# A change to a kernel

A Trainium2 kernel in Tile. Each change is traced through the code before it is run; then its result is given, and at the end why.

## The inputs

From the reference program:

~~~python
kernel_name = 'mk_xattn_ffn_d1_seqx_r4_3b9cda'
~~~

The reference program's inputs, by name, type and shape:

~~~text
x: float32 [8, 256, 512]
ctx_2048: float32 [8, 256, 512]
mask_Bx1x2048_fk1: float32 [8, 1, 512]
L0_xattn_Wq: float32 [256, 256]
L0_xattn_bq: float32 [256]
L0_xattn_Wk: float32 [256, 256]
L0_xattn_bk: float32 [256]
L0_xattn_Wv: float32 [256, 256]
L0_xattn_bv: float32 [256]
L0_ffn_router_w: float32 [8, 512]
L0_ffn_shared_gate: float32 [352, 512]
L0_ffn_shared_up: float32 [352, 512]
L0_ffn_shared_down: float32 [512, 352]
L0_ffn_w_gate: float32 [8, 352, 512]
L0_ffn_w_up: float32 [8, 352, 512]
L0_ffn_w_down: float32 [8, 512, 352]
~~~

## The kernel

This version passes the check below. Parts that the changes do not touch are left out, as marked.

~~~python
from collections import deque
from contextlib import ExitStack
import concourse.bass as bass
import concourse.tile as tile
from concourse import mybir
from concourse.masks import make_identity, make_upper_triangular
from concourse._compat import with_exitstack
F32 = mybir.dt.float32
BF16 = mybir.dt.bfloat16
I32 = mybir.dt.int32
AF = mybir.ActivationFunctionType
ALU = mybir.AluOpType
AX = mybir.AxisListType
PSUM = bass.MemoryType.PSUM
P = 128
B, C, T = 8, 256, 512
HEADS, HD = 16, 16
E, I = 8, 352
NKC = T // P
ICH = [(0, 128), (128, 128), (256, 96)]
ECH = [(0, 128), (128, 128), (I - 128, 128)]
BIG = 1.0e6
EPS = 1e-5
NG = 4
NSTEP = 4
NB = B - 1
NS = 2 * B
ROWS = NS * P
NOWHERE = 2 * ROWS
NT = 2 * NS + E - 1
SURE = 2 * 2 * NB - (E - 1)
SIZES = (SURE, NT - SURE)
# ... lines 33 to 38 stand in the diff
    ctx: ExitStack,
    tc: tile.TileContext,
    x: bass.AP,
    src: bass.AP,
    mask: bass.AP,
    Wq: bass.AP,
    bq: bass.AP,
    Wk: bass.AP,
    bk: bass.AP,
    Wv: bass.AP,
    bv: bass.AP,
    router_w: bass.AP,
    shared_gate: bass.AP,
    shared_up: bass.AP,
    shared_down: bass.AP,
    w_gate: bass.AP,
    w_up: bass.AP,
    w_down: bass.AP,
    out: bass.AP,
):
    nc = tc.nc
    ctx.enter_context(tc.manual_schedule())
    def pool(name, bufs, **kw):
        return ctx.enter_context(tc.tile_pool(name=name, bufs=bufs, **kw))
    const = pool("const", 1)
    wts = pool("wts", 1)
    one = pool("one", 1)
    two = pool("two", 2)
    three = pool("three", 3)
    four = pool("four", 4)
    five = pool("five", 5)
    six = pool("six", 6)
    ten = pool("ten", 10)
    dram = pool("dram", 1, space=bass.MemoryType.DRAM)
    ps_s = pool("ps_s", 1, space=PSUM)
    ps_av = pool("ps_av", 1, space=PSUM)
    ps_m = pool("ps_m", 2, space=PSUM)
    ring = deque([1, 2, 0])
    ENDING = [False]
    def bank(shape, dt, name, own=False):
        ring.rotate(-1)
        i = 0 if own else ring[-1]
        if i == 0:
            return ps_m.tile(shape, dt, tag="long", name=name, bufs=1)
        if i in (3, 4):
            return ps_s.tile(shape, dt, tag=f"s{i - 2}", name=name)
        if i == 5:
            return ps_av.tile(shape, dt, tag="av", name=name)
        return ps_m.tile(shape, dt, tag="mm", name=name)
    turn = [0]
    def evacuate(dst, ps):
        turn[0] ^= 1
        if turn[0]:
            nc.vector.tensor_copy(dst, ps)
        else:
            nc.scalar.copy(dst, ps)
    BESIDE = [False]
    def multiply(ps, weights, moving, **flags):
        m = weights.shape[-1]
        step = 32 if BESIDE[0] else P
        for j in range(0, m, step):
            cols = slice(j, min(j + step, m))
            nc.tensor.matmul(ps[cols], weights[:, cols], moving, **flags)
    S = {}
    def load_batch(b):
        mb = one.tile([P, T], F32, tag="mb", name=f"mb{b}")
        nc.sync.dma_start(out=mb, in_=mask[b, 0].partition_broadcast(P))
        ct = one.tile([P, 2, T], F32, tag="ctx", name=f"ctx{b}")
        nc.sync.dma_start(out=ct, in_=src[b].rearrange("(h p) t -> p h t", p=P))
        S[b].update({"mb": mb, "ctx": ct})
    def load_x(b):
        xt = three.tile([P, 2, T], F32, tag="x", name=f"x{b}")
        nc.sync.dma_start(out=xt, in_=x[b].rearrange("(h p) t -> p h t", p=P))
        S[b] = {"x": xt}
    def load_square(W, queue=nc.scalar):
        nat = five.tile([P, 2, C], F32, tag="acc", name="wnat")
        queue.dma_start(out=nat, in_=W.rearrange("(o p) c -> p o c", p=P))
        return nat
    S[0] = {
        "x": three.tile([P, 2, T], F32, tag="x", name="x0"),
# ... lines 119 to 148 left out
    identb = const.tile([P, P], BF16, name="identb")
    before = const.tile([P, P], BF16, name="before")
# ... lines 151 to 156 left out
    wrap = const.tile([P, B * E - 1], F32, name="wrap")
    pack = const.tile([P, PACK3 + PACK8], F32, name="pack")
    so_far = const.tile([P, B, E], F32, name="so_far")
    place0 = const.tile([P, 2, 2], F32, name="place0")
    twice = const.tile([P, P], BF16, name="twice")
    HZ = []
    for i in range(2):
        HZ.append(const.tile([P, I], BF16, name=f"hz{i}"))
    bvb = const.tile([P, C], F32, name="bvb")
    NM = []
    for i in range(2):
        nm = const.tile([P, 32], F32, name=f"nm{i}")
        NM.append(nm)
# ... lines 170 to 172 left out
    zs = dram.tile([2 * ROWS, T], BF16, name="zs")
    ACC = [[dram.tile([P, T], F32, name=f"accd{b}_{tt}") for tt in range(2)] for b in range(NB - 1)]
    scattered, FETCHED, LATE_ROWS, PICKED = {}, [], [], []
    def scatter(to, rows, what, **bounds):
        i = nc.gpsimd.indirect_dma_start(
            to[:, :], bass.IndirectOffsetOnAxis(ap=rows, axis=0), what, None, **bounds
        ).ins
        for j in FETCHED if to is xs else ():
            tc.declare_no_dep(i, j, reason="these tiles hold rows of other batches alone")
        if to is xs and FETCHED:
            LATE_ROWS.append(i)
        for j in PICKED if to is zs else ():
            tc.declare_no_dep(i, j, reason="tiles from here on hold no rows of these tokens")
        before = scattered.setdefault(to.name, [])
        for j in before:
            tc.declare_no_dep(i, j, reason="a row that is written twice gets the same values")
        before.append(i)
    terms = const.tile([P, 2, 2, NG // 2], F32, name="terms")
    def row_terms():
        nc.vector.memset(terms, 0.0)
        for a in range(2):
# ... lines 194 to 196 left out
            nc.vector.tensor_scalar(beta[:, 0, a : a + 1], R0, -BIG, None, ALU.mult)
            nc.vector.tensor_add(beta[:, 1, a : a + 1], R0, R1)
            for R, big in ((R1, -BIG), (R0, BIG)):
                nc.vector.scalar_tensor_tensor(
                    terms[:, 0, a], R.to_broadcast([P, 2]), big, terms[:, 0, a], ALU.mult, ALU.add
# ... lines 202 to 204 left out
    def bias_terms():
# ... lines 206 to 208 left out
        def spread_out():
            for side in range(2):
                for a in range(2):
                    nc.vector.scalar_tensor_tensor(
                        alpha[:, side, a], pt[:, side], mine[:, a : a + 1], terms[:, side, a], ALU.mult, ALU.add
# ... lines 214 to 234 left out
    def weight_thunks():
        def up_rows(W, dst, ic):
            i0, n = ICH[ic]
# ... lines 238 to 245 left out
        def down_rows(W, dst, hc):
            nat = five.tile([P, I], F32, tag="acc", name="wnat")
            nc.sync.dma_start(out=nat, in_=W[hc * P : (hc + 1) * P, :])
            def go():
                pt = ps_m.tile([P, 3, P], F32, tag="mm", name="pt")
                for ic, (i0, n) in enumerate(ICH):
                    nc.tensor.transpose(pt[:n, ic, :], nat[:, i0 : i0 + n], ident)
# ... lines 253 to 256 left out
        def of(gate, up, down, gu, d):
            for m, W in ((0, gate), (1, up)):
                for ic in range(3):
                    yield lambda W=W, m=m, ic=ic: up_rows(W, gu[:, m], ic)
            for hc in range(NKC):
                yield lambda hc=hc: down_rows(down, d, hc)
        todo = list(of(shared_gate, shared_up, shared_down, sguT, sdT))
        ahead = deque()
        def one_more():
            while todo and len(ahead) < 4:
                ahead.append(todo.pop(0)())
# ... lines 268 to 291 left out
    def normal(out, row, stats, engine):
        mv, rs = stats
        off = four.tile([P, 1], F32, tag="off", name="off")
        engine.tensor_scalar(off, mv[:, 0:1], rs, -1.0, ALU.mult, ALU.mult)
        engine.tensor_scalar(out, row, rs, off, ALU.mult, ALU.add)
    def mask_context(b, engine=nc.gpsimd):
# ... lines 298 to 310 left out
    def project_v(b, sc):
# ... lines 312 to 321 left out
        def rows():
            for a in range(2):
                nc.vector.scalar_tensor_tensor(
                    V[:, sc, :, :, 2 * a, :].rearrange("p c j d -> p (c j) d"),
                    by_side(bvb)[:, a], mcol[:, b * 4 + sc : b * 4 + sc + 1], by_side(ps)[:, a],
                    ALU.mult, ALU.add,
                )
        return product, rows
    def whole_v(b, sc):
        product, rows = project_v(b, sc)
        for kc in range(2):
            product(kc)
        rows()
    QK = {}
    EXTRA = {}
    def extra_rows(G, side, engine, which=(0, 1)):
        b, g = divmod(G, NG)
        if True:
            for a in which:
# ... lines 341 to 344 left out
                else:
                    engine.tensor_scalar(t, S[b]["mb"], at, be, ALU.mult, ALU.add)
                EXTRA[G + a, side] = t
    def project_qk(G, side):
# ... lines 349 to 356 left out
        def rows(a):
            t = four.tile([P, T], F32, tag="qk"[side], name=f"{'qk'[side]}{G + a}")
            nc.vector.scalar_tensor_tensor(
                t, ps, mine[:, a : a + 1], EXTRA.pop((G + a, side)), ALU.mult, ALU.add
            )
            QK.setdefault(G + a, [None, None])[side] = t
        return product, rows
    nm_first = three.tile([P, NSTEP, P], F32, tag="e", name="nm_first")
    def row_max(G, tci, half, tag="s1", later=False):
        q, k = QK[G]
        ps = ps_s.tile([P, 2, T], F32, tag=tag, name=tag)
        for jj in range(2):
            r = slice(32 * (2 * half + jj), 32 * (2 * half + jj) + 32)
            nc.tensor.matmul(ps[:, jj, :], q[r, tci * P : (tci + 1) * P], k[r, :], start=True, stop=True)
        if G:
            c0 = 8 * half + tci
            to = NM[G % 2][:, c0 : c0 + 5 : 4]
        else:
            c0 = 64 * half + HD + 2
# ... lines 376 to 400 left out
    def exp_scores(G, sc, half, tag="s2"):
# ... lines 402 to 405 left out
        for jj in range(2):
            r = slice(32 * (2 * half + jj), 32 * (2 * half + jj) + 32)
            nc.tensor.matmul(ps[:, jj, :], k[r, sc * P : (sc + 1) * P], q[r, :], start=True, stop=True)
        home = SPARE.get((G, sc, half))
# ... lines 410 to 417 left out
        ET[G, sc][half] = e
# ... lines 419 to 453 left out
    def residual(b, tt, engine=nc.gpsimd):
# ... lines 455 to 461 left out
    def token_norm(b, tt, engine=nc.gpsimd):
# ... lines 463 to 473 left out
    def turn_tokens(b, tt):
# ... lines 475 to 484 left out
        if b == B - 1:
            round_tokens(b, tt, nc.vector)
    def round_tokens(b, tt, engine=nc.gpsimd):
# ... lines 488 to 493 left out
    def route(b, tts=(0, 1), rows_first=False):
# ... lines 495 to 538 left out
        def left():
            nc.vector.scalar_tensor_tensor(sm("left"), t[0], -2.0, t["w"], ALU.mult, ALU.add)
# ... lines 541 to 544 left out
        def parts():
            t["part"] = part = one.tile([P, 2, n, E], F32, tag=f"r{n}_part", name="part")
            nc.vector.scalar_tensor_tensor(part, both, 0.5, of_choice(t["comb16"]), ALU.mult, ALU.mult)
# ... lines 548 to 567 left out
        def rows():
# ... lines 569 to 587 left out
        of = lambda f, i: lambda: f(i)
        pick = lambda i: [of(best, i), of(hit, i), of(ranked, i)]
        chain = [
            logits, largest, shift, total, share_of, weights, *pick(0),
            of(first, 0), of(only, 0), left, *pick(1), of(first, 1), of(only, 1),
        ]
        places = [count, counted, rows, place]
# ... lines 595 to 617 left out
    def expert_map(part):
        n = NB + part
# ... lines 620 to 624 left out
        def sm(nm, k=B):
# ... lines 626 to 629 left out
        def ceiling():
            nc.vector.tensor_scalar(sm("to", B + 1)[:, 1 : n + 1], t["c"][:, :n], P / 2 - 0.5, ROUND, ALU.add, ALU.add)
        def tiles():
            to = t["to"][:, 1 : n + 1]
            nc.vector.tensor_scalar(to, to, ROUND, 1.0 / P, ALU.subtract, ALU.mult)
        def floor():
            nc.vector.tensor_scalar(sm("f", 1)[:, 0], t["c"][:, n - 1], P / 2 - 0.5, ROUND, ALU.subtract, ALU.add)
        def whole():
            f = t["f"][:, 0]
            nc.vector.tensor_scalar(f, f, ROUND, 1.0 / P, ALU.subtract, ALU.mult)
# ... lines 640 to 644 left out
            nc.vector.tensor_copy(t["to"][:, 0], M["done"])
        def fresh():
            nc.vector.tensor_sub(sm("d")[:, :n], t["to"][:, 1 : n + 1], t["to"][:, :n])
        def upto_each():
            t["part"] = three.tile([P, B, E, E], F32, tag="extra", name="part")
# ... lines 650 to 659 left out
        def shifts():
            g = sm("c")[:, :n]
            nc.vector.scalar_tensor_tensor(g, every(base0), 1.0 / P, t["to"][:, 1 : n + 1], ALU.mult, ALU.add)
# ... lines 663 to 685 left out
        def packed():
            t["rhs"] = rhs = one.tile([P, PACK3 + PACK8], BF16, tag="m_rhs", name="rhs")
            nc.vector.tensor_scalar(rhs[:, :PACK3], pack[:, :PACK3], t["r"][:, :1], None, ALU.mult)
            nc.vector.tensor_scalar(rhs[:, PACK3:], pack[:, PACK3:], t["r"][:, 1:], None, ALU.mult)
# ... lines 690 to 697 left out
        def counted(x):
            nc.vector.tensor_scalar(x, x, float(SURE), None, ALU.min)
# ... lines 700 to 704 left out
        def covered():
# ... lines 706 to 710 left out
        first = [held, ceiling, tiles] + ([floor, whole, limited] if part == 0 else [begun, limited])
        if part == 0:
            split = [lambda: (not_taken(), taken(), covered(), done())]
# ... lines 714 to 720 left out
    def expert_tiles():
        XT, HT = {}, {}
        AHEAD = 3
        ROW, NAMED, EIGHT, WHO = ([], []), ([], []), ([], []), {}
        of_part = lambda t: (1, t - SURE) if t >= SURE else (0, t)
        def fetch(t):
# ... lines 727 to 733 left out
            loads = [nc.sync.dma_start_transpose(out=XT[t], in_=xs[bass.ds(row, P), :T]).ins]
            WHO[t] = ten.tile([P, 4], BF16, tag="who", name="who")
            queue = nc.sync
            if NAMED[part] and t % 2:
                queue, row = nc.scalar, row_in(NAMED[part], i)
            loads.append(queue.dma_start(out=WHO[t], in_=xs[bass.ds(row, P), T : T + 4]).ins)
            if part == 0:
                for i in loads:
                    for j in LATE_ROWS:
                        tc.declare_no_dep(i, j, reason="this tile holds rows of other batches alone")
# ... lines 744 to 754 left out
        def numbers(what, n, engine, top):
            why = "experts and rows are bounded where they are counted"
# ... lines 757 to 760 left out
            return v
        def experts(part):
            EIGHT[part].extend(numbers(M["e", part], (SIZES[part] + 7) // 8, mybir.EngineType.PE, 8**8 - 1))
        def weights_of(t, W, n, at):
            per, cols = W
            if (t, per) not in FIRST:
                find(t, per)
            return cols[:, bass.ds(FIRST[t, per] + at, n)]
        def find(t, per):
            part, i = of_part(t)
            v, i = EIGHT[part][i // 8], i % 8
            first = nc.tensor.to_reg(((v // 8**i) % 8 if i else v % 8) * per)
            FIRST[t, per] = nc.tensor.snap(
                first, min_val=0, max_val=(E - 1) * per, guaranteed_mod_val=0, out_of_modulus=per
            )
        def gate_up_of(t):
            xT = XT.pop(t)
            pg = bank([P, I], F32, "eg")
            pu = bank([P, I], F32, "eu")
            for m, ps in ((0, pg), (1, pu)):
                for kc in range(NKC):
                    if (m, kc) == (1, NKC - 1) and 0 < t:
                        find(t - 1, DN[0])
                    nc.tensor.matmul(
                        ps, xT[:, kc, :], weights_of(t, GU, I, (m * NKC + kc) * I),
                        start=(kc == 0), stop=(kc == NKC - 1),
                    )
            th = two.tile([P, I], F32, tag="th", name="eth")
            nc.scalar.activation(th, pg, AF.Tanh, scale=0.5)
            nc.vector.scalar_tensor_tensor(HZ[t % 2], th, 1.0, pu, ALU.add, ALU.mult)
            fetch(t + AHEAD)
        def turn_h(t):
            ps = bank([P, 3, P], BF16, "pht")
            for ic, (i0, n) in enumerate(ECH):
                nc.tensor.transpose(ps[:, ic, :], HZ[t % 2][:, i0 : i0 + n], identb)
            HT[t] = two.tile([P, 3, P], BF16, tag="hT", name="hT")
            evacuate(HT[t], ps)
        def down_of(t):
            ht = HT.pop(t)
            ps = bank([P, T], F32, "ey")
            for ic in range(3):
                nc.tensor.matmul(ps, ht[:, ic, :], weights_of(t, DN, T, ic * T), start=(ic == 0), stop=(ic == 2))
            who = WHO.pop(t)
            y = late("mb", 2)[:, t % 6, :] if t % 6 < 2 else late("xm")[:, t % 6 - 2, :]
            nc.scalar.activation(y, ps, AF.Copy, scale=who[:, 2:4].bitcast(F32))
            scatter(zs, who[:, :2].bitcast(I32), y, bounds_check=2 * ROWS - 1, oob_is_err=False)
        def stream(first, end):
            todo = []
            for t in range(first, end + 2):
                if t < end:
                    todo.append((1.3, lambda t=t: gate_up_of(t)))
                if first + 2 <= t:
                    todo.append((0.7, lambda t=t: down_of(t - 2)))
                if first + 1 <= t <= end:
                    todo.append((0.2, lambda t=t: turn_h(t - 1)))
            return todo
        return lambda: [fetch(t) for t in range(AHEAD)], named, experts, stream(0, NT)
    def give_back():
        halves = [(b, tt) for b in range(B) for tt in range(2)][:NS]
        room = deque(
            [four.tile([P, T], F32, tag=tag, name="again") for tag in "qk" for _ in range(3)]
        )
        for _ in range(3):
            e = three.tile([P, 2, T], F32, tag="e", name="again2")
            room.extend(e[:, i, :] for i in range(2))
        byrow = zs.rearrange("(r c) t -> r c t", c=2)
        Z = []
        def rooms(pool, tag, n, tiles=1):
            for _ in range(tiles):
                z = pool.tile([P, n, 2, T], BF16, tag=tag, name="z_" + tag)
                Z.extend(z[:, j] for j in range(n))
        def all_rooms():
            rooms(two, "V", 3, 2)
            rooms(three, "extra", 1, 3)
            rooms(two, "xT", 2)
            rooms(three, "x", 2, 2)
            rooms(five, "acc", 1)
        def again(b, tt):
            S[b]["acc", tt] = a = room.popleft()
            nc.gpsimd.dma_start(out=a, in_=ACC[b][tt])
# ... lines 841 to 847 stand in the diff
            for c in range(2):
                nc.vector.tensor_add(a, a, Z[n][:, c, :])
        def store(n, queue):
            b, tt = halves[n]
            queue.dma_start(out=out[b, tt * P : (tt + 1) * P, :], in_=S[b]["acc", tt])
        return (
            deque(lambda of=of: again(*of) for of in halves[: 2 * (NB - 1)]),
            results, add, store, lambda n, c: Z[n][:, c, :],
        )
    def shared_units(b, own):
        s, t = S[b], {}
        n = ICH[2][1]
        more = E if b < B - 1 else 0
        def product(ps, m, ic, more=0):
            i0, n = ICH[ic]
            return [
                lambda kc=kc: multiply(
                    ps, sguT[:, m, kc, i0 : i0 + n + more], s["xT"][:, kc, :], start=(kc == 0), stop=(kc == NKC - 1)
                )
                for kc in range(NKC)
            ]
        def gate():
            th = two.tile([P, 2, C], F32, tag="th", name="th")
            nc.scalar.activation(th, t[0], AF.Tanh, scale=0.5)
            t["th"] = th
        def first(ic=slice(0, 2)):
            nc.vector.scalar_tensor_tensor(t["h"][:, ic, :], t["th"][:, ic, :], 1.0, t[1][:, ic, :], ALU.add, ALU.mult)
        def rest(m):
            if m == 0:
                t["h"] = one.tile([P, 3, C], F32, tag="hs", name="h")
                t["gu"] = bank([P, 2, C], F32, "pgu", own)
                return product(t["gu"][:n, m, :], m, 2)
            return product(t["gu"][: n + more, m, :], m, 2, more)
        def last():
            th = two.tile([P, C], F32, tag="th", name="th")
            nc.scalar.activation(th[:n, :], t["gu"][:n, 0, :], AF.Tanh, scale=0.5)
            nc.vector.scalar_tensor_tensor(t["h"][:n, 2, :], th[:n, :], 1.0, t["gu"][:n, 1, :], ALU.add, ALU.mult)
            if more:
                s["logT"] = logT = one.tile([E, C], F32, tag="logT", name="logT")
                nc.scalar.copy(logT, t["gu"][n : n + E, 1, :])
        def part(m, ic):
            if ic == 0:
                t[m] = bank([P, 2, C], F32, "pg" if m == 0 else "pu", own)
            return product(t[m][:, ic, :], m, ic)
        def fine(begin, end=None):
            todo = []
            def go(kc):
                if kc == 0:
                    todo.extend(begin())
                todo[kc]()
                if kc == NKC - 1 and end:
                    end()
# ... lines 900 to 906 stand in the diff
                    t["y"] = bank([P, T], F32, "psy", b != NB - 1)
# ... lines 908 to 914 stand in the diff
                return
            halfway = own and tt == 1 and b < NB - 1
            if half == 1 and (ic == 2 or ic == 1 and halfway):
                acc = s["acc", tt]
                if halfway:
                    cols = slice((ic - 1) * T // 2, ic * T // 2)
                else:
                    cols = slice(0, T)
                nc.vector.scalar_tensor_tensor(acc[:, cols], t["y"][:, cols], 0.5, acc[:, cols], ALU.mult, ALU.add)
                if ic == 2 and b < NB - 1:
                    nc.sync.dma_start(out=ACC[b][tt], in_=acc)
            elif ic == 2 and half is None:
                acc = s["acc", tt]
                nc.vector.scalar_tensor_tensor(acc, t["y"], 0.5, acc, ALU.mult, ALU.add)
                if b < NB - 1:
                    nc.sync.dma_start(out=ACC[b][tt], in_=acc)
        def final(tt):
            acc, y = s["acc", tt], t["y", tt]
            for c in range(2):
                nc.tensor.matmul(y, twice, own_results(2 * b + tt, c), start=False, stop=(c == 1))
            for i, queue in enumerate((nc.sync, nc.scalar)):
                cols = slice(i * T // 2, (i + 1) * T // 2)
                nc.vector.scalar_tensor_tensor(acc[:, cols], y[:, cols], 0.5, acc[:, cols], ALU.mult, ALU.add)
                queue.dma_start(out=out[b, tt * P : (tt + 1) * P, cols], in_=acc[:, cols])
        units = (
            fine(lambda: rest(0)) + fine(lambda: rest(1), last)
            + fine(lambda: part(0, 0)) + fine(lambda: part(0, 1), gate)
            + fine(lambda: part(1, 0)) + fine(lambda: part(1, 1), (lambda: first(1)) if own else first)
            + (
# ... lines 944 to 950 stand in the diff
    last = B * NG
    LEAD = 2
    STEPS = 8 * NG
    SHARED = [
        (10, 1), (11, 3), *((n, 1) for n in range(12, 25)), (25, 2), (26, 1), *((n, 1) for n in range(29, 32)),
        *((STEPS + n, 1) for n in range(5)), (STEPS + 5, 2), (STEPS + 6, 1), (STEPS + 7, 3), (STEPS + 8, 1),
        (STEPS + 9, 1),
    ]
    SOONER = [(n, 1 + n % 2 * 2) for n in range(10, 22)]
    FIRST_ROWS = [
# ... lines 961 to 967 stand in the diff
        *((STEPS + n, 1) for n in range(12, 16)),
    ]
    def spread(plan, items, at):
        items = [go[1] if isinstance(go, tuple) else go for go in items]
        for n, count in at:
            while len(plan) <= n:
                plan.append([])
            for _ in range(count):
                plan[n].append(items.pop(0))
        assert not items
    def busy(n, into=None):
        for _ in range(n):
            nc.tensor.transpose(into or idle, ident, ident)
    idle = ps_av.tile([P, P], F32, tag="av", name="idle")
    def square(nat, dst, scale, *where):
        pt = turn_square(nat, *where).rearrange("p k (c o) -> p k c o", c=2)
        if scale == 1.0:
            nc.scalar.copy(dst, pt)
        else:
            nc.scalar.mul(dst, pt, scale)
    s0 = S[0]
    s0["xm"] = one.tile([P, 2, T], F32, tag="xm", name="xm0")
    def shifted(i):
        mv, rs = s0["stats", i]
        nc.vector.scalar_tensor_tensor(
            s0["xm"][:, i, :], s0["x"][:, i, :], mv[:, 0:1], s0["mb"], ALU.subtract, ALU.mult
        )
    def scaled(i):
        nc.scalar.mul(s0["xm"][:, i, :], s0["xm"][:, i, :], s0["stats", i][1])
    row_terms()
    busy(9)
    spread_out = bias_terms()
    ps = ps_m.tile([P, T], F32, tag="mm", name="psm")
    nc.tensor.matmul(ps, top, mrow, start=True, stop=True)
    nc.scalar.copy(s0["mb"], ps)
    start_stats(0, 0)
    spread_out()
    shifted(0)
    extra_rows(0, 0, nc.scalar, (0,))
    busy(2)
    square(wq_nat, WqT, 0.25, ps_s, "s2")
    start_stats(0, 1)
    scaled(0)
    shifted(1)
    busy(3)
    square(wk_nat, WkT, 1.0, ps_s, "s1")
    extra_rows(0, 1, nc.scalar, (0,))
    busy(6)
    nc.vector.tensor_scalar(s0["xm"][:, 1, :], s0["xm"][:, 1, :], s0["stats", 1][1], None, ALU.mult)
    mask_context(0, nc.vector)
    q_part, q_rows = project_qk(0, 0)
    k_part, k_rows = project_qk(0, 1)
    q_part(0)
    busy(2)
    q_part(1)
    q_rows(0)
    for kc in range(2):
        k_part(kc)
    k_rows(0)
    extra_rows(0, 0, nc.scalar, (1,))
    extra_rows(0, 1, nc.scalar, (1,))
    wv = turn_square(wv_nat, ps_s, "s2")
    busy(5)
    nc.scalar.copy(WvT, wv)
    q_rows(1)
    k_rows(1)
    for nm in (nm_first, *NM):
        nc.gpsimd.memset(nm, 0.0)
    for e in range(E):
        nc.gpsimd.memset(rank[:, e : e + 1], float(E - e))
    nc.gpsimd.tensor_copy(identb, ident)
    make_upper_triangular(nc, before, 1.0, diag=False)
    nc.gpsimd.memset(onesb, 1.0)
    nc.gpsimd.memset(upto, 0.0)
    for e in range(E):
        nc.gpsimd.memset(base0[:, e : e + 1], float(ROWS * e))
        nc.gpsimd.memset(upto[:, e, : e + 1], 1.0)
    for i in range(8):
        nc.gpsimd.memset(eights[:, i : i + 1], float(8**i))
    for i in range(3):
        nc.gpsimd.memset(thirds[:, i : i + 1], float(P**i))
    nc.gpsimd.iota(spot, [[SURE, 2]], channel_multiplier=1, allow_small_or_imprecise_dtypes=True)
# ... lines 1050 to 1052 left out
    mnat = five.tile([B * 4, P], F32, tag="acc", name="mnat")
    nc.sync.dma_start(out=mnat, in_=mask.rearrange("b o (c p) -> (b o c) p", p=P))
    mcol = const.tile([P, B * 4], F32, name="mcol")
    mturn = const.tile([P, B * BLOCKS], F32, name="mturn")
# ... lines 1057 to 1062 left out
    for r in range(8):
# ... lines 1064 to 1068 left out
        if r == 0:
            pt = ps_m.tile([P, B * 4], F32, tag="long", name="pt", bufs=1)
            nc.tensor.transpose(pt, mnat, ident[: B * 4, : B * 4])
# ... lines 1072 to 1094 left out
            in_=blank.rearrange("p (o t) -> p o t", o=1).to_broadcast([P, r1 - r0, WIDE]),
        )
    clears = [(1.0, lambda i=i: clear(i)) for i in range(E * PIECES)]
    FFN = {
        0: {4: residual, 6: token_stats, 7: token_norm, 9: turn_tokens, 14: round_tokens},
        2: {6: residual, 7: token_stats, 8: token_norm, 9: turn_tokens, 10: round_tokens},
    }
    LAST_FFN = {3: residual, 5: token_stats}
    LATER, NEWV = {}, {}
    SPARE.update({(last - 2, 3, 0): "x", (last - 1, 1, 0): "x", (last - 1, 3, 0): "V"})
    V_AT = {
        21: [(0, 0), (0, 1), (0, 2)], 23: [(1, 0), (1, 1)], 24: [(1, 2)],
        27: [(2, 0), (2, 1), (2, 2), (3, 0)], 28: [(3, 1), (3, 2)],
    }
    later = []
    extra_rows(2, 0, nc.gpsimd)
    project = {}
    def project_pair(G):
        at = 8 * (G - 2)
        sides = {}
        def put(n, go):
            project.setdefault(at + n, []).append(go)
        def part(n, side, kc):
            def go():
                if kc == 0:
                    sides[side] = project_qk(G, side)
                sides[side][0](kc)
            put(n, go)
        def rows(n, side, a):
            put(n, lambda: sides[side][1](a))
        extra = lambda n, side: put(n, lambda: extra_rows(G, side, nc.gpsimd))
        def whole(side, places):
            for kc, n in enumerate(places[:2]):
                part(n, side, kc)
            for a, n in enumerate(places[2:]):
                rows(n, side, a)
        if G == 2:
            whole(0, (1, 1, 1, 2))
            extra(1, 1)
            whole(1, (3, 3, 3, 4))
        elif G % 4 == 2:
            extra(-5, 0)
            whole(0, (-3, -1, -1, 0))
            extra(1, 1)
            whole(1, (1, 3, 3, 8))
        else:
            extra(-5, 1)
            whole(1, (-3, -1, -1, 0))
            extra(1, 0)
            whole(0, (1, 3, 3, 4))
    for G in range(2, last, 2):
        project_pair(G)
    for b in range(B):
        plan = later + [[] for _ in range(STEPS - len(later))]
        if b == 0:
            spread(plan, clears, [(n, 1) for n in range(8, 45) if n % 8 != 4])
            spread(plan, weights, [(11, 1), (13, 1), (15, 1), (27, 1), (29, 1), (31, 1)])
        if 1 <= b <= 4:
            for n in range(6):
                plan[5 * n + 1].append(casts.pop(0))
        if 2 <= b <= 5:
            for n in range(6):
                plan[(9, 12, 16, 20, 25, 28)[n]].append(turns.pop(0))
        if b == 1:
            plan[14].append(packing)
        if b == NB - 1:
            for n in range(4):
                plan[4 * n + 18].append(lambda n=n: nc.gpsimd.memset(dT[: 3 * P - I, 2 * n : 2 * n + 2, 2], 0.0))
        if 0 < b < B - 1:
            spread(plan, route(b - 1), ROUTE)
            units, early = shared_units(b - 1, True)
            spread(plan, units, SHARED)
            plan[28].append(early)
        elif b == B - 1:
            units, early = shared_units(b - 1, True)
            spread(plan, units[:24], SOONER)
            plan[20].append(early)
            units = units[24:]
            first_rows = route(b - 1, rows_first=True)
            row_map, numbers_of, covered = expert_map(0)
# ... lines 1175 to 1181 stand in the diff
            plan[29] += [lambda: divide(last - 2), lambda: experts(0)]
            plan[26] += [lambda: token_norm(b, 0, nc.vector)]
        later = plan[STEPS:]
        plan = plan[:STEPS]
        for g in range(NG):
            G = NG * b + g
            for h in range(8):
                st, half = divmod(h, 2)
                short = G == 0 and h < 6
                R = 8 * (G + 1) + h + LEAD - short
                if (G or h) and R // 8 < last:
                    row_max(R // 8, (R % 8) // 2, R % 2)
                largest = take_max(G + 1) if h == 7 - LEAD and G + 1 < last and not short else None
                final = R // 8 >= last
                if not final:
                    exp_scores(G, st, half if short else 1 - half)
                elif half == 0:
                    exp_scores(G, st, 1, "s1")
                    exp_scores(G, st, 0, "s2")
                if 0 < b and 8 * g + h == (17 if b < B - 1 else 15):
                    plan[8 * g + h].pop(0)()
                if G == 0 and h == 0:
                    row_max(1, 0, 1)
                BESIDE[0] = half == 0 and (st > 0 or G > 0)
                if half == 0 and st > 0:
                    attend(G, st - 1)
                if G > 0 and h == 0:
                    attend(G - 1, NSTEP - 1)
                if largest:
                    largest()
                if G > 0:
                    pb, pg = divmod(G - 1, NG)
                    if h == 1:
                        turn_sums(G - 1)
                    if h == 2 and G < last - 1:
                        divide(G - 1)
                    if b == pb == B - 1 and pg == 1:
                        if h in LAST_FFN:
                            LAST_FFN[h](pb, 0)
                    elif pg % 2 == 1 and h == 3:
                        for n, do in FFN[g].items():
                            LATER[8 * G + n] = (lambda do=do, pb=pb, tt=pg // 2: do(pb, tt)), do
                    if LATER.get(8 * G + h, (0, turn_tokens))[1] is not turn_tokens:
                        LATER.pop(8 * G + h)[0]()
                n = 8 * g + h
                if b + 2 < B:
                    if n == 24:
                        load_x(b + 2)
                    elif n == 30:
                        start_stats(b + 2, 1)
                if b + 1 < B:
                    if n == (4 if b else 8):
                        load_batch(b + 1)
                    elif n == 7 and b:
                        start_stats(b + 1, 0)
                    elif n == (8 if b else 10):
                        mask_context(b + 1)
                    elif n == 9 or n == 11:
                        start_norm(b + 1, n // 11)
                    elif n in V_AT:
                        for sc, kc in V_AT[n]:
                            if kc == 0:
                                NEWV[sc] = project_v(b + 1, sc)
                            if kc < 2:
                                NEWV[sc][0](kc)
                            else:
                                NEWV.pop(sc)[1]()
                if b == 0 and n == 2:
                    load_x(1)
                elif b == 0 and n in (7, 8):
                    start_stats(1, n - 7)
                if b == 0 and g == 0 and h in (0, 5, 7):
                    whole_v(0, (0, 5, 7).index(h) + 1)
                for go in project.pop(8 * G + h, ()):
                    go()
                for go in plan[8 * g + h]:
                    go()
                if 8 * G + h in LATER:
                    LATER.pop(8 * G + h)[0]()
                if G == 0 and h == 5:
                    row_max(1, 3, 1)
                    take_max(1)()
                    busy(3, ps_m.tile([P, P], F32, tag="long", name="idle", bufs=1))
    BESIDE[0] = False
    tiles, units = deque(tiles), deque(units)
    def some(todo, n):
        for _ in range(min(n, len(todo))):
            go = todo.popleft()
            (go[1] if isinstance(go, tuple) else go)()
    attend(last - 1, NSTEP - 1)
    turn_sums(last - 1)
    ring.extend([3, 4, 5])
    ENDING[0] = True
    some(units, 6)
    named(0)
    some(tiles, 1)
    divide(last - 1)
    some(tiles, 2)
    some(units, len(units))
    again, results, add, store, own_results = give_back()
    AT = {
        2: [lambda: turn_tokens(B - 1, 0), lambda: residual(B - 1, 1, nc.vector)],
        3: [lambda: token_stats(B - 1, 1)],
        4: [lambda: token_norm(B - 1, 1, nc.vector)],
# ... lines 1286 to 1298 stand in the diff
        some(tiles, 3)
        for go in AT.get(n, ()):
            go()
        some(short, PARTS.get(n, 0))
        if again and (n < 9 or n > 20 and n % 2 == 0):
            again.popleft()()
        if 33 <= n < 36:
            results(at_hand, nc.scalar)
            at_hand += 1
        elif n >= 36:
            for _ in range(3):
                results(at_hand, nc.sync)
                at_hand += 1
        if n >= 35:
            if n > 35:
                store(added - 1, nc.gpsimd)
            add(added)
            added += 1
# ... lines 1317 to 1323 stand in the diff
    some(fill, 2)
    some(tiles, 1)
    while at_hand < NS:
# ... lines 1327 to 1342 stand in the diff
    "L0_ffn_router_w", "L0_ffn_shared_gate", "L0_ffn_shared_up", "L0_ffn_shared_down",
    "L0_ffn_w_gate", "L0_ffn_w_up", "L0_ffn_w_down",
]
_OUTS = [((B, C, T), "float32")]
def kernel(**inputs):
    import numpy as _np
    import concourse.bacc as _bacc
    import concourse.tile as _tile
    from concourse import mybir as _mybir
    from concourse.bass_utils import run_bass_kernel_spmd as _run
    nc = _bacc.Bacc("TRN2", target_bir_lowering=False, num_devices=1)
    arrays, args = {}, []
    for name in _INS:
        a = _np.ascontiguousarray(inputs[name])
        arrays[f"in_{name}_dram"] = a
        args.append(nc.dram_tensor(f"in_{name}_dram", a.shape, _mybir.dt.from_np(a.dtype), kind="ExternalInput").ap())
    for i, (shape, dtype) in enumerate(_OUTS):
        dt = _mybir.dt.from_np(_np.dtype(dtype))
        args.append(nc.dram_tensor(f"out_{i}_dram", shape, dt, kind="ExternalOutput").ap())
    with _tile.TileContext(nc) as tc:
        xattn_ffn_kernel(tc, *args)
    r = _run(nc, [arrays], core_ids=[0])
    got = tuple(r.results[0][f"out_{i}_dram"] for i in range(len(_OUTS)))
    return got[0]
~~~

## The check

Each version is built for the chip and then run in the instruction-level simulator with its race detector on. The run must end, and the outputs must be finite and agree with the reference within bounds. A version can fail by a data race, a semaphore race, a deadlock, NaN or inf, wrong values, a read of memory that it has not written, or a refusal by the build. The simulator fills memory that was never written with NaN and refuses most reads of bytes that still belong to an earlier tile. Tile gives a tile its slot at its first write; tiles of one tag take their slots in the order in which the code first writes them, while other ready work may be reordered; a deadlock over slots is found when the kernel is built. The race detector takes semaphore waits and drains, with what follows from them, as order. Queue order serves between TensorE's matmuls and transposes, except in the row-tile case below; on another engine it does not order a compute instruction's write after an earlier compute instruction's read, whatever the distance. It also counts as data races, when nothing orders them, two engines on one PSUM bank and 32-partition quadrant, reads included; two matmuls from different row tiles of one tiling mode into one bank and quadrant; and two Pool instructions in which different Q7 cores both read or both write the same 16 partitions, the cores being counted from each operand's start partition. A wait on an engine's compute instruction covers its earlier compute instructions. Most reads of SBUF or PSUM bytes last written under another tensor's name are refused, padding included.

## Change 1, to the kernel above

~~~diff
--- before.py
+++ after.py
@@ -33,6 +33,7 @@
 STARTS = (0, SURE)
 PACK3, PACK8 = (max(SIZES) + 2) // 3, (max(SIZES) + 7) // 8
 ROUND = 1.5 * 2**23 * P
+SETTLED = [SURE + max(E, 2 * (2 * b + 2) - SURE + E - 1) for b in range(B)]
 WIDE = T + 32
 @with_exitstack
 def xattn_ffn_kernel(
@@ -841,7 +842,13 @@
         def results(n, queue):
             if not Z:
                 all_rooms()
-            PICKED.append(queue.dma_start(out=Z[n], in_=byrow[n * P : (n + 1) * P]).ins)
+            assert len(scattered[zs.name]) >= SETTLED[n // 2]
+            load = queue.dma_start(out=Z[n], in_=byrow[n * P : (n + 1) * P]).ins
+            for j in scattered[zs.name][SETTLED[n // 2] :]:
+                tc.declare_no_dep(load, j, reason="these tiles hold no rows of these tokens")
+            for j in scattered[zs.name][SETTLED[n // 2] - 8 : SETTLED[n // 2]]:
+                tc.add_manual_dep(load, j.name, mybir.DependencyInfo(mybir.DependencyClass.Sync, mybir.DependencyReason.DATA), reason="these tiles may hold rows of these tokens")
+            PICKED.append(load)
         def add(n):
             b, tt = halves[n]
             a = S[b]["acc", tt]
@@ -900,7 +907,7 @@
             return [(0.43, lambda kc=kc: go(kc)) for kc in range(NKC)]
         def down(tt, ic, half=None):
             i0, n = ICH[ic]
-            if ic == 0 and not half:
+            if not half and ic == (0 if own else 2):
                 if (b, tt) == (B - 1, 1):
                     t["y"] = ps_av.tile([P, T], F32, tag="av", name="psy")
                 else:
@@ -908,7 +915,7 @@
             cols = slice(None) if half is None else slice(half * T // 2, (half + 1) * T // 2)
             multiply(
                 t["y"][:, cols], t["h"][:n, ic, tt * P : (tt + 1) * P], sdT[:n, ic, cols],
-                start=(ic == 0), stop=(ic == 2 and b < B - 1),
+                start=(ic == (0 if own else 2)), stop=(ic == 2 and own),
             )
             if b == B - 1:
                 t["y", tt] = t["y"]
@@ -944,7 +951,7 @@
                 [(0.43, lambda tt=tt, ic=ic, half=half: down(tt, ic, half))
                  for tt in range(2) for half in range(2) for ic in range(3)]
                 if own else
-                [(0.86, lambda tt=tt, ic=ic: down(tt, ic)) for tt in range(2) for ic in range(3)]
+                [(0.86, lambda tt=tt, ic=ic: down(tt, ic)) for tt in range(2) for ic in (2, 0, 1)]
             )
         )
         return (units, lambda: first(0)) if own else (units, final)
@@ -961,7 +968,7 @@
         (15, 2), (16, 2), (17, 1), (18, 2), (19, 2), (20, 2), (21, 3), (22, 4), (23, 12),
     ]
     ROW_MAP = [(24, 11), (25, 10)]
-    FETCH_AT = 26
+    FETCH_AT = 28
     ROUTE = [
         (17, 1), (18, 1), (19, 1), (20, 2), (21, 1), (22, 2), (24, 2), (25, 2), (26, 1), (27, 2), (28, 1),
         (29, 3), (31, 1), (STEPS + 1, 1), (STEPS + 9, 1), (STEPS + 10, 1), (STEPS + 11, 2),
@@ -1175,7 +1182,7 @@
             fetch, named, experts, tiles = expert_tiles()
             spread(plan, first_rows, FIRST_ROWS)
             spread(plan, row_map, ROW_MAP)
-            plan[FETCH_AT] += numbers_of + [fetch] + covered
+            plan[FETCH_AT] += numbers_of + [fetch]
             plan[22] += [lambda: ring.remove(0)]
             plan[22] += [go for _, go in units[:2]]
             units = units[2:]
@@ -1286,13 +1293,14 @@
         5: [lambda: turn_tokens(B - 1, 1)],
         19: [lambda: named(1)],
         20: [lambda: experts(1)],
+        24: [lambda: nc.gpsimd.tensor_scalar(twice, identb, 2.0, None, ALU.mult)],
     }
     rows = route(B - 1, rows_first=True)
     row_map, numbers_of, _ = expert_map(1)
     short = deque(
-        rows[:-3] + row_map[:4] + rows[-3:-2] + row_map[4:9] + rows[-2:-1] + row_map[9:14] + rows[-1:] + row_map[14:] + numbers_of
+        covered + rows[:-3] + row_map[:4] + rows[-3:-2] + row_map[4:9] + rows[-2:-1] + row_map[9:14] + rows[-1:] + row_map[14:] + numbers_of
     )
-    PARTS = {6: 1, 7: 6, 8: 6, 9: 5, 10: 5, 11: 4, 12: 5, 13: 6, 14: 7, 15: 3, 16: 2, 17: 2}
+    PARTS = {6: 2, 7: 6, 8: 6, 9: 5, 10: 5, 11: 4, 12: 5, 13: 6, 14: 7, 15: 3, 16: 2, 17: 2}
     at_hand, added = 0, 0
     n = 2
     while len(tiles) > 3:
@@ -1317,7 +1325,6 @@
         n += 1
     assert not short and not again
     more, final = shared_units(B - 1, False)
-    nc.gpsimd.tensor_scalar(twice, identb, 2.0, None, ALU.mult)
     fill = deque(more)
     some(fill, 2)
     some(tiles, 2)
@@ -1327,16 +1334,25 @@
         results(at_hand, nc.sync)
         at_hand += 1
     store(added - 1, nc.gpsimd)
-    some(fill, 20)
-    while added < 2 * NB:
+    def add_next():
+        nonlocal added
         add(added)
-        store(added, nc.gpsimd if added % 2 else nc.sync)
+        store(added, nc.gpsimd if added < 10 else nc.sync)
         added += 1
+    for n in range(20):
+        some(fill, 1)
+        if n in (0, 2, 6, 9, 12, 15):
+            add_next()
     ring.remove(5)
-    some(fill, 3)
+    for n in range(3):
+        some(fill, 1)
+        add_next()
     final(0)
-    some(fill, 3)
+    some(fill, 1)
+    add_next()
+    some(fill, 2)
     final(1)
+    assert added == 2 * NB and not fill
 _INS = [
     "x", "ctx_2048", "mask_Bx1x2048_fk1",
     "L0_xattn_Wq", "L0_xattn_bq", "L0_xattn_Wk", "L0_xattn_bk", "L0_xattn_Wv", "L0_xattn_bv",
~~~

### Trace

1. The hunks, in order.
- `SETTLED`: per batch, a count of `zs` scatters.
- `results`: adds an assert, `declare_no_dep` against scatters from `SETTLED` on, and manual Sync edges to the eight scatters before it. Touches `zs`, `Z[n]`, `PICKED`.
- `down`: for `own=False` the tile `t["y"]` is allocated at `ic == 2`.
- `down`: `start` moves to `ic == 2` for `own=False`; `stop` becomes `ic == 2 and own`.
- Unit order for `own=False` becomes `(2, 0, 1)`.
- `FETCH_AT` goes from 26 to 28.
- `covered` leaves `plan[FETCH_AT]`.
- The write of `twice` moves to `AT[24]`.
- `covered` goes to the head of `short`; `PARTS[6]` goes from 1 to 2.
- The old write of `twice` is removed.
- Tail: `add`/`store` are interleaved with `fill`; the store queue changes; a closing assert is added.

2. Numbers. `NB=7`, `NS=16`, `NT=39`, `SURE=21`. `SETTLED[b] = 21 + max(8, 4b-10)`: 29 for b=0..4, then 31, 35, 39. `stream(0, 39)` holds 39×3 = 117 items. Step t=0 has one item, t=1 has two, t=2..38 have three, t=39 has two, t=40 has one.

3. The tile loop and the new assert. Before the loop `some(tiles, 1)` and `some(tiles, 2)` consume t=0 and t=1, leaving 114. Each trip takes three, so trip n is step t=n and runs `down_of(n-2)`. The loop ends at three left: 111/3 = 37 trips, n=2..38. After `some(tiles, 3)` of trip n there are n-1 scatters into `zs`.
- n=33, 34, 35: `results` 0, 1, 2 with 32, 33, 34 scatters; 29 needed.
- n=36: 3, 4, 5 with 35. n=37: 6, 7, 8 with 36. n=38: 9, 10, 11 with 37; b=5 needs 31.
- After the loop `some(tiles, 2)` and `some(tiles, 1)` complete 39 scatters, then `results` 12..15 need 35, 35, 39, 39.
The assert holds at every call.

4. Do the dropped edges leave a real read unordered? The load of rows 0..127 at n=33 drops its edges to scatters 29..31. `scatter` already declares later scatters free of loads in `PICKED` ("tiles from here on hold no rows of these tokens"), which in the passing code first applies from scatter 32. The new claim is that tiles 29 onward hold no rows of batches 0..4, 31 onward none of batch 5, 35 onward none of batch 6. Tiles 21..38 are the 18 tiles of part 1. Batches 0..b give `2*(2b+2)` tiles' worth of rows. `counted` caps part 0 at `SURE`, and E-1 = 7 is the rounding margin across experts. For b=7 this gives 32-21+7 = 18, which equals `NT - SURE`, so the formula agrees with the passing constants. The floor of 8 covers one partial tile per expert. `shifts` works from `t["to"]`, a per-batch ceiling, and `fresh` takes per-batch differences, consistent with part 1 being ordered by batch. The lines that order the tiles are left out.

5. Are the scatters before `SETTLED` still waited for? Only the slice `[SETTLED:]` is declared free, so scatters 0..SETTLED-1 keep their tracked read-after-write edge. The last eight also get explicit Sync edges. The Trainium skill, DMA: Bandwidth & Descriptors, states that DMAs on one queue are not ordered by completion and that only the completion semaphore orders them. The direction of `add_manual_dep(load, j.name, ...)`: `j` is already traced and `load` is new, and the argument order matches `declare_no_dep(load, j)`. With the load waiting, the edge doubles the tracked one. The opposite reading would form a cycle at build, which is a residual risk and not shown by the code.

6. The accumulation of `t["y"]` for b=7. `own=True` is unchanged: allocation and `start` at ic 0, and `stop` at `ic == 2`, since every `own` call has b ≤ 6. For `own=False`, `half` is None and the order is 2, 0, 1. At ic 2 the tile is allocated and `multiply` runs with `start=True` over 128 partitions × 512 fp32, one bank. The operands are `t["h"][:96, 2, ...]` and `sdT[:96, 2]`, with K=96. `BESIDE[0]` is False, so each call is one matmul with M=128. ic 0 and ic 1 add with K=128, `final` adds twice and stops. The Trainium skill, PSUM — Partial Sum Buffer, says the first flag clears the bits by output bank and quadrants, so K plays no part. All operands start at partition 0, as did the K=96 matmul before. `t["h"][:96, 2]` is written by `last` in unit 8, well ahead. `t["y", tt] = t["y"]` follows each call, so `final` finds the tile.

7. PSUM slots in the tail. For tt=0, `bank(..., b != NB - 1)` has `own=True` and takes tag `long`. For tt=1 the tile takes `av`. `ring.remove(5)` stays after 24 fill units and before the down units, so the sequence of `bank` calls is unchanged by the interleaving; `add` and `store` use no PSUM.

8. Tail counts. `fill` has 24+6 = 30 units: 2+2+20+3+1+2 = 30. `added` is 4 after n=35..38. `add_next` runs 6+3+1 = 10 times, giving 14 = `2*NB`. The closing assert holds. All `results` up to 15 are issued before `add(4)`, so each `Z[n]` has its writer first. `store` 4..9 go on GpSimd, 10..13 on Sync, each to separate rows of `out`; `final` writes batch 7 alone.

9. `twice`. It is written on GpSimd at n=24, which the loop reaches, from `identb`, both SBUF. Its neighbours on the Pool queue are DMAs (`scatter`, `again`). Its operands start at partition 0, so cores match earlier Pool accesses of `identb`. The first read is in `final(0)`, tracked.

10. `covered` moved. It is a one-element list (`split = [lambda: (not_taken(), taken(), covered(), done())]`), matching `PARTS[6]` growing by one, so `assert not short` holds. It now runs at n=6, ahead of `rows` and of `begun`, which copies `M["done"]`. The question is whether its inputs in `t` lose their slots before then. The part-1 map thunks, which reuse `sm` tags, run after it. `t["part"]` has tag `extra` in `three`; `extra_rows` stops with the projection of G=30, placed by `project_pair` at steps up to 8·28+8, before `row_map` at plan 24. Which tiles `covered` reads is left out.

11. `FETCH_AT = 28`. `row_map` ends at 25, `experts(0)` runs at 29 after `numbers_of` at 28, and `named(0)` and the tiles come after the loop. `fetch` follows the `xs` scatters of plan 15..23. The `who` tiles are first written later, in the same order.

12. Weighing. The asserts, the PSUM group and the moved writes close on printed lines. The riskiest new access is the `results` load of `byrow` against scatters from `SETTLED` on; it is closed by the `SETTLED` line, whose last value equals `NT`, with tracked edges kept below it. Possible failures in order: a race on `zs` if the tile order differs from the formula, then a build cycle from the manual edge. Neither is certain, and the version is expected to pass.

Verdict before the run: it passes the check (chance of passing: 66 in 100).

### Result

The version passed the check.

## Why change 1 passed

A near version failed with a data race:

~~~text
RaceCondition: Single-core race (core 0)
READ(zs_153) without proper synchronization with prior op WRITE(zs_153) that updates DMASW2_49 to 208, but this READ only waited on DMASW2_49 >= 192. Both are SDMA packets (numbered per (queue, engine) ring, over the whole run, in the order their producers registered them): prior is packet #98 on SWDGE queue 0 (qPoolDynamic) engine 0; current is packets on HWDGE queue of SP (qSPDynamicHW) engines 0,1,2,3,4,5,6,7,8,9,10,11,12,13,14,15 (#309 on engine 0): different DMA queues, and nothing but a waited semaphore orders packets across queues. Remedy: wait the earlier DMA's semaphore before issuing [cut]
[cut]
~~~

From that version to this one:

~~~diff
--- before.py
+++ after.py
@@ -847,4 +847,6 @@
             for j in scattered[zs.name][SETTLED[n // 2] :]:
                 tc.declare_no_dep(load, j, reason="these tiles hold no rows of these tokens")
+            for j in scattered[zs.name][SETTLED[n // 2] - 8 : SETTLED[n // 2]]:
+                tc.add_manual_dep(load, j.name, mybir.DependencyInfo(mybir.DependencyClass.Sync, mybir.DependencyReason.DATA), reason="these tiles may hold rows of these tokens")
             PICKED.append(load)
         def add(n):
~~~

The weakest place is the load in `results`, `queue.dma_start(out=Z[n], in_=byrow[n * P : (n + 1) * P])`, which reads `zs` rows written by GpSimd scatters. The deciding rule is in the message and in the Trainium skill, DMA: Bandwidth & Descriptors, which agree: only a waited completion semaphore orders one DMA after another on a different queue.

The earlier kernel had no `declare_no_dep` in `results`, so each load waited for the scatters issued before it. The change frees the load from `scattered[zs.name][SETTLED[n // 2] :]`. The near version stops there and races. A read of `zs_153` on the SP queue waits for `DMASW2_49 >= 192`, while the write raises that semaphore to 208, so the wait is one DMA completion of 16 short.

The `tc.add_manual_dep` loop over `[SETTLED[n // 2] - 8 : SETTLED[n // 2]]` restores the missing wait. The message names neither the load nor the tile. The reader is a load issued on `nc.sync`, so not `results` 0 to 2. The writer is likely one of the eight scatters below `SETTLED`. Its wait was likely carried only by a later, now freed scatter on the same semaphore; Tile spreads software DMAs over eight of them.

Whether `SETTLED` bounds the rows for other routings, or on the chip: not run.

The trace in hindsight. The right outcome came partly by a wrong cause. Steps 5 and 12 found the risky load but closed it on tracked edges. Step 5 is false: scatters "keep their tracked read-after-write edge" and "the edge doubles the tracked one". Without the manual edges the load waited for 192 where 208 was needed. Step 12's "with tracked edges kept below it" repeats this; the `add_manual_dep` loop closes it. The counts of steps 2, 3 and 8 recount correctly. Step 5 guessed at the builder; steps 4, 10 and 11 rested on left-out lines. The result settles that the manual edge forms no build cycle, and that the tile order fits `SETTLED` for these inputs in the simulator.

To carry over. When a change frees a DMA read from the newest of many DMA writes with `declare_no_dep`, check which line still makes it wait for the completion of the older writes it needs. Do not treat explicit Sync edges added beside it as duplicates of tracked ones.
